# A change to a kernel

A Trainium2 kernel in raw Bass. Each change is traced through the code before it is run; then its result is given, and at the end why.

## The inputs

From the reference program:

~~~python
kernel_name = 'mk_adaln_attn_ffn_d1_seqx_r8_38d985'
~~~

The reference program's inputs, by name, type and shape:

~~~text
x: float32 [128, 32, 512]
itok_B_0_15: int32 [128]
itok_B_3_7: int32 [128]
L0_cond_weights: float32 [16, 32, 32]
L0_attn_w_qkv: float32 [1536, 512]
L0_attn_q_ln_w: float32 [512]
L0_attn_q_ln_b: float32 [512]
L0_attn_k_ln_w: float32 [512]
L0_attn_k_ln_b: float32 [512]
L0_attn_w_out: float32 [512, 512]
L0_cond2_weight: float32 [8, 512, 512]
L0_ffn_gate_w: float32 [512, 8]
L0_ffn_up_w: float32 [512, 1024]
L0_ffn_down_w: float32 [1024, 512]
L0_ffn_fc1_w: float32 [512, 256]
L0_ffn_fc2_w: float32 [256, 512]
L0_ffn_expert_w: float32 [256, 256]
L0_ffn_ln_gamma: float32 [512]
L0_ffn_ln_beta: float32 [512]
~~~

## The kernel

This version passes the check below. Parts that the changes do not touch are left out, as marked.

~~~python
from contextlib import ExitStack
import numpy as np
import concourse.bass as bass
from concourse import mybir
F32 = mybir.dt.float32
F32R = mybir.dt.float32r
BF16 = mybir.dt.bfloat16
I32 = mybir.dt.int32
U16 = mybir.dt.uint16
ALU = mybir.AluOpType
ACT = mybir.ActivationFunctionType
AX = mybir.AxisListType
P = 128
BATCHES, SEQ, DM = 128, 32, 512
TOKENS = BATCHES * SEQ
BPT = P // SEQ
TILES = TOKENS // P
KC = DM // P
# ... lines 19 to 23 left out
RP = P // ROWS
# ... lines 25 to 30 left out
FC = INNER // P
# ... lines 32 to 36 left out
UP_CHUNKS = KC * INNER // DM
ROUTE_CHUNKS = KC
CHUNKS = UP_CHUNKS + ROUTE_CHUNKS + FC
EARLY_GROUPS = 2
ROW_TILES, HALF = 2, P // 2
# ... lines 42 to 81 left out
def program(nc, x, style_ids, adapter_ids, style_w, wqkv, wo, qk_ln, w2, w_up, w_down, fc1t, expert,
# ... lines 83 to 100 left out
    def sem(name):
        return top.enter_context(nc.semaphore(name))
# ... lines 103 to 108 left out
    banks23, banks47 = psum("banks23", [P, 2, DM]), psum("banks47", [P, 2, DM])
    B5, B6 = (psum(f"bank{i}", [P, DM])[:, :] for i in (5, 6))
    pair = psum("pair", [P, 2, DM])
    B2, B3, B4, B7 = banks23[:, 0, :], banks23[:, 1, :], banks47[:, 0, :], banks47[:, 1, :]
# ... lines 113 to 125 left out
    w2t = tiles_in(loaded)("w2t", [P, KC, DM])
    loaded.close()
    w2_lo = sb("w2_lo", [P, KC, DM], F32R)
    w2_hi = sb("w2_hi", [P, KC, DM], F32R)
    xgT_hi = sb("xgT_hi", [P, DM], F32R)
    xgT_lo = sb("xgT_lo", [P, DM], F32R)
    xg = [sb(f"xg{i}", [P, DM]) for i in range(2)]
# ... lines 133 to 164 left out
    before = psb("before", [P, BATCHES])
    after = psb("after", [P, BATCHES])
# ... lines 167 to 184 left out
    k_hl = asb("k_hl", [P, 2, KC * P], BF16)
# ... lines 186 to 202 left out
    on = asb("on", [P, BPT, HG, HD])
# ... lines 204 to 209 left out
    TOK = GROUP * P
# ... lines 211 to 254 left out
    w_low = rsb("w_low", [P, DM], F32R)
    w_high = rsb("w_high", [P, DM], F32R)
# ... lines 257 to 261 left out
    w_raw = x1g[0]
    lnw = cst[:, C_BIAS:C_IDENT].rearrange("p (a n) -> p a n", a=2)
    route_f = [early_route[:, 0, :], early_route[:, 1, :], total[0], total[1]]
    s_style = sem("s_style")
    s_cst, s_ids, s_masks, s_qkln = sem("s_cst"), sem("s_ids"), sem("s_masks"), sem("s_qkln")
    s_fc1, s_fc2, s_lat, s_latc = sem("s_fc1"), sem("s_fc2"), sem("s_lat"), sem("s_latc")
    s_route, s_routec, s_kept = sem("s_route"), sem("s_routec"), sem("s_kept")
    s_stage = [sem(f"s_stage{i}") for i in range(4)]
    s_whi, s_wlo = sem("s_whi"), sem("s_wlo")
    s_t = sem("s_t")
    s_tp = sem("s_tp")
    s_tables = sem("s_tables")
    STEP_AT_RANK, STEP_FIRST, STEP_ONEHOT = 9, 21, 24
    a_x = [sem(f"a_load{i}") for i in range(XR)]
    a_rows = [sem(f"a_rows{i}") for i in range(XR)]
    a_store = [sem(f"a_store{i}") for i in range(2)]
    names = ("style", "h", "hhi", "hlo", "pq", "pk", "pv", "cq", "ck", "bn", "aggr", "eps", "neg", "rstd", "shift",
             "qn", "kn", "tq", "tk", "qT", "kT", "qhi", "qlo", "khi", "klo", "kx", "cv", "vhi",
             "vlo", "vx", "s", "sb", "max", "sub", "exp", "pT", "phi", "plo", "o", "rec",
             "on", "ot", "ohi", "olo", "r", "x1", "ones", "zero")
    A = {n: sem(f"a_{n}") for n in names}
    PER = {"bn": 2, "sb": 2, "on": 2, "kx": 16 * HPR, "vx": 16 * BPT}
    T = TILES
    LAG = 6
    LAST = T - LAG - 1
    EARLY = 5
    SHORT = 4
    def slot_up(m):
        return LAST + 1 + 2 * m
    def slot_down(m):
        return LAST + 2 + 2 * m
    def upto(e, name, i):
        if i >= 0:
            e.wait_ge(A[name], PER.get(name, 1) * (i + 1))
    r_raw, r_high, r_bank, r_low, r_kept = (sem(f"r_{n}") for n in ("raw", "high", "bank", "low", "kept"))
    m_gate, m_ghi, m_glo = sem("m_gate"), sem("m_ghi"), sem("m_glo")
    m_up = [sem("m_up_low"), sem("m_up_high")]
# ... lines 299 to 305 stand in the diff
    d_whi, d_wlo = sem("d_whi"), sem("d_wlo")
    f_ln, f_y = sem("f_ln"), sem("f_y")
    f_x1 = [sem(f"f_res{i}") for i in range(2)]
    f_out = [sem(f"f_out{i}") for i in range(2)]
    fn = ("word", "hi", "lo", "g", "gc", "gt", "gtc", "log", "best", "w", "u", "relu", "act", "uhi", "ulo", "rp", "dr", "route",
          "tot", "bn", "aggr", "eps", "rstd", "gam", "bet", "res")
    S = {n: sem(f"f_{n}_") for n in fn}
# ... lines 313 to 322 left out
    def in_halves(t):
        return LAG - 1 <= t < T - 2
    def half(banks, n):
        return banks[:, :, n * KC * HALF:(n + 1) * KC * HALF].rearrange("p g (c t) -> p c g t", c=KC)
    def whole(bank_):
        return bank_.rearrange("p (c g t) -> p c g t", c=KC, g=ROW_TILES)
    def slot_halved(s):
# ... lines 330 to 340 stand in the diff
        return min((BPT * GROUP * (m + 1) - 1 + (ADAPTERS - 1) * (BPT - 1)) // BPT, SLOTS - 1)
    with nc.Block() as block:
        @block.sync
        def _(e):
# ... lines 345 to 360 left out
            def store_route(c):
                e.wait_ge(s_routec, c + 1)
                e.dma_start(route_rows[:, c, :], route_f[c][:, :]).then_inc(s_kept, 16)
            store_route(0)
            e.dma_start(gate_raw[:, :, :], gate).then_inc(m_gate, 16)
# ... lines 366 to 372 stand in the diff
            def load_chunk(n):
                if n:
                    e.wait_ge(r_kept, 32 * n)
                if n < UP_CHUNKS:
                    half = DM * (n % 2)
                    src = w_up[:, n // 2, half:half + DM]
                elif n < UP_CHUNKS + ROUTE_CHUNKS:
                    e.wait_ge(s_kept, 16 * KC)
                    src = route_rows[:, n - UP_CHUNKS, :]
                else:
                    src = w_down[:, n - UP_CHUNKS - ROUTE_CHUNKS, :]
                e.dma_start(w_raw[:, :], src).then_inc(r_raw, 16)
            def keep_chunk(n):
                e.wait_ge(r_high, n + 1)
                e.dma_start(ffn_parts[0][n], w_high[:, :].bitcast(F32)).then_inc(r_kept, 16)
                e.wait_ge(r_low, n + 1)
                e.dma_start(ffn_parts[1][n], w_low[:, :].bitcast(F32)).then_inc(r_kept, 16)
            def load_y(m):
                rows = slice(TOK * m, TOK * m + TOK)
# ... lines 392 to 397 left out
                for c in range(KC):
                    for n in range(2):
                        cols = slice(DM * n + P * c, DM * n + P * c + P)
                        e.dma_start(yt[:, c, n, :], y_rows[rows, cols], transpose=True).then_inc(f_y, 16)
            def load_planes(j):
                m, c = j // KC, j % KC
                rows = slice(TOK * m, TOK * m + TOK)
# ... lines 405 to 410 left out
                for n in range(2):
                    cols = slice(DM * n + P * c, DM * n + P * c + P)
                    e.dma_start(planes[:, n, :], y_rows[rows, cols], transpose=True).then_inc(p_in, 16)
# ... lines 414 to 427 left out
            def spread_k(t):
                upto(e, "khi", t)
                upto(e, "klo", t)
                upto(e, "s", t - 1)
                src = k_hl if t < T - 1 else k_last
                for h in range(HPR):
                    e.dma_start(kx[h::HPR, h, :, :], src[h::HPR, :, :]).then_inc(A["kx"], 16)
            def spread_v(t):
# ... lines 436 to 438 left out
                for b in range(BPT):
                    rows = slice(SEQ * b, SEQ * b + SEQ)
                    e.dma_start(vx[rows, b, :, :, :], v_hl[t % VR][rows, :, :, :]).then_inc(A["vx"], 16)
            def store_x1(t):
                upto(e, "x1", t)
                e.dma_start(x1_rows[P * t:P * t + P, :], x1t[t % 2][:, :]).then_inc(a_store[t % 2], 16)
            for i in range(T - 1):
                if i >= 4:
                    spread_v(i - 3)
                if i >= 5:
# ... lines 449 to 473 stand in the diff
            upto(e, "tq", T - 2)
            load_back(0, 1, 0, 1)
            upto(e, "tk", T - 2)
            load_back(0, 1, 2, 3)
            spread_k(T - 2)
            upto(e, "tq", T - 1)
            load_back(0, 1, 1, 2)
            upto(e, "tk", T - 1)
# ... lines 482 to 485 left out
            spread_k(T - 1)
            spread_v(T - 2)
            store_x1(T - 4)
            load_w2(slot_up(0))
# ... lines 490 to 497 left out
            e.wait_ge(r_kept, 32 * CHUNKS)
# ... lines 499 to 506 left out
            for m in range(GROUPS):
                if m == 0:
                    for n in range(2):
                        e.wait_ge(a_store[n], 16 * (T // 2))
                    e.wait_ge(r_kept, 32 * CHUNKS)
# ... lines 512 to 514 left out
                if slot_down(m) < SLOTS:
                    load_w2(slot_down(m))
# ... lines 517 to 520 left out
                if slot_up(m + 1) < SLOTS:
                    load_w2(slot_up(m + 1))
# ... lines 523 to 527 left out
        def _(e):
            def style(t):
                e.wait_ge(a_x[t % XR], 16 * (t // XR + 1))
# ... lines 531 to 536 stand in the diff
                m.then_inc(A["h"], 1)
            def project(t, n, into, name):
                upto(e, "hlo", t)
                e.wait_ge(s_wlo, n + 1)
                hi, lo = h_hi[t % 2], h_lo[t % 2]
                for c in range(KC):
                    for k, (a, b) in enumerate(((hi, wqkv_hi), (hi, wqkv_lo), (lo, wqkv_hi))):
# ... lines 544 to 560 left out
                                         skip_group_check=True)
                m.then_inc(A["o"], 1)
# ... lines 563 to 572 stand in the diff
                            rows = slice(HALF * g, HALF * g + HALF)
                            dst = turned_values[:, g, :].rearrange("p (j b q) -> p j b q", j=ROW_TILES, b=BPT)
                            m = e.transpose(dst[:, :, b, :], on[rows, b, :, :].rearrange("p g d -> p (g d)"),
                                            ident[rows, rows])
                    else:
                        m = e.transpose(B4[:, P * b:P * b + P],
                                        on[:, b, :, :].rearrange("p g d -> p (g d)"), ident)
                m.then_inc(A["ot"], 1)
            def out_project(t):
                upto(e, "olo", t)
# ... lines 583 to 585 left out
                upto(e, "x1", t - 1)
                for j in range(BPT):
                    for k, (a, b) in enumerate(((o_hi, wo_hi), (o_hi, wo_lo), (o_lo, wo_hi))):
                        m = e.matmul(B6, a[:, j, :], b[:, j, :], start=(j == 0 and k == 0),
                                     stop=(j == BPT - 1 and k == 2))
                m.then_inc(A["r"], 1)
            def turn_qk(t, src, done, into, name):
                upto(e, done, t)
                e.wait_ge(s_masks, 16)
                for c in range(KC):
                    if in_halves(t):
                        for g in range(ROW_TILES):
                            rows = slice(HALF * g, HALF * g + HALF)
# ... lines 599 to 603 left out
            def scores(t):
                for n in ("qhi", "qlo", "kx"):
                    upto(e, n, t)
                upto(e, "on", t - 2)
                for c in range(KC):
                    for k, (a, n) in enumerate(((q_hi, 0), (q_lo, 0), (q_hi, 1))):
                        for j in range(BPT):
                            q = slice(SEQ * j, SEQ * j + SEQ)
                            for g in range(ROWS):
                                rows = slice(RP * g, RP * g + RP)
                                m = e.matmul(pair[q, g, P * c:P * c + P], a[rows, c, q],
                                             kx[rows, :, n, P * c + SEQ * j:P * c + SEQ * j + SEQ],
                                             start=(k == 0), stop=(k == 2), skip_group_check=True)
                m.then_inc(A["s"], 1)
            def turn_slot(s, into):
                e.wait_ge(d_x[s % 2], 16 * (s // 2 + 1))
                if s == 0:
# ... lines 621 to 634 stand in the diff
                m.then_inc(d_t, 1)
# ... lines 636 to 654 stand in the diff
                for m_ in range(LC):
                    for k in range(LC):
# ... lines 657 to 659 left out
            def make_route(c):
                e.wait_ge(s_latc, LC)
                e.wait_ge(s_fc2, 16)
                if c >= 2:
                    e.wait_ge(s_routec, c)
# ... lines 665 to 668 left out
            def y_ready(m):
                if m < EARLY_GROUPS:
                    e.wait_ge(p_back[m], 96 if m == 0 else 32)
                else:
                    e.wait_ge(S["lo"], KC * (m - EARLY_GROUPS + 1))
# ... lines 674 to 692 left out
            def up(m, f):
# ... lines 694 to 696 left out
                if n == 0:
                    e.wait_ge(m_up[0], 64)
                    e.wait_ge(d_mc, LAST + 1)
# ... lines 700 to 735 left out
            for j in range(BPT):
                q = slice(SEQ * j, SEQ * j + SEQ)
                e.matmul(B2[q, 0:TILES], cst[:, C_VAL:C_COL], at_rank[:, j::BPT], start=True, stop=True)
                m = e.matmul(B3[q, 0:TILES], style_of[:, :], at_rank[:, j::BPT], start=True, stop=True)
# ... lines 740 to 742 left out
            e.matmul(B4[:, 0:1], after[:, :], first[:, :], start=True, stop=True).then_inc(s_tp, 1)
            style(0)
            e.wait_ge(s_t, STEP_ONEHOT)
            for j in range(BPT):
                e.matmul(B5[SEQ * j:SEQ * j + SEQ, 0:SLOTS], row_of[:, :], onehot[:, j::BPT],
                         start=True, stop=True)
            e.matmul(B7[0:1, 0:SLOTS], idc[:, :], onehot[:, 0::BPT], start=True, stop=True) \
                .then_inc(s_tp, 1)
# ... lines 751 to 759 stand in the diff
                upto(e, "qhi", i - 2)
                upto(e, "qlo", i - 2)
                project(i, 1, B3, "pk")
            def project_v(i):
# ... lines 764 to 766 left out
                upto(e, "khi", i - 2)
                upto(e, "klo", i - 2)
                if i > LAG:
# ... lines 770 to 776 stand in the diff
                    upto(e, "cv", t + 1)
                turn_qk(t, kn[t % 2], "kn", k_at(t), "tk")
            for i in range(T - 1):
# ... lines 780 to 784 left out
                if i in (2, 3, 4):
                    make_route(i - 1)
# ... lines 787 to 796 stand in the diff
                    style(i + 1)
                if i >= 2:
                    scores(i - 2)
                if i >= LAG:
# ... lines 801 to 806 stand in the diff
            project_k(T - 1)
            project_v(T - 1)
            turn_slot(LAST, B7)
            turn_values(T - 5)
            turn_k(T - 2)
            turn_q(T - 2)
            scores(T - 3)
            adapt_slot(LAST, B2)
            e.wait_ge(d_tl, LAST + 1)
            turn_qk(T - 1, qn[(T - 1) % 2], "qn", q_at(T - 1), "tq")
            upto(e, "khi", T - 2)
            upto(e, "klo", T - 2)
            turn_qk(T - 1, kn[(T - 1) % 2], "kn", k_at(T - 1), "tk")
# ... lines 820 to 840 left out
            for m in range(GROUPS):
                ahead = m + 1 < GROUPS
                for f in range(first_up(m), FC):
# ... lines 844 to 852 left out
                    if f == slot_at(m)[1] and slot_up(m) < SLOTS:
                        if m:
                            e.wait_ge(S["route"], GROUP * m)
                        else:
                            upto(e, "qhi", T - 1)
                            upto(e, "qlo", T - 1)
                        adapt_slot(slot_up(m), B7)
                if ahead and m:
                    gate_products(m + 1)
                if slot_down(m) < SLOTS:
                    e.wait_ge(S["relu"], FC * m + FC - 1)
                    turn_slot(slot_down(m), B2)
                for t in range(GROUP):
# ... lines 866 to 870 left out
                    if t == 0 and slot_down(m) < SLOTS:
                        e.wait_ge(S["relu"], FC * m + FC)
                        adapt_slot(slot_down(m), B3)
        @block.scalar
        def _(e):
            def slot_in(s, bank_):
                e.wait_ge(d_t, s + 1)
                if s:
# ... lines 879 to 885 stand in the diff
                e.wait_ge(d_w2, 16 * (s + 1))
                if s:
                    e.wait_ge(d_m, s)
                e.activation(w2_hi[:, :, :], w2t[:, :, :], ACT.Copy).then_inc(d_whi, 1)
            def slot_out(s, bank_):
# ... lines 891 to 895 left out
                for n in range(2):
                    k = e.activation(ys[s % 2][:, n, :], halves(bank_, n), ACT.Copy)
                k.then_inc(d_mc, 1)
# ... lines 899 to 908 stand in the diff
            def fetch_up(ready, part, first_, last_):
                dst = (up_hi, up_lo)[part][:, first_:last_:2, :]
                e.dma_start(dst.bitcast(F32), ffn_parts[part][first_:last_:2].rearrange("c p n -> p c n")) \
                    .then_inc(ready, 16)
            def join_planes(j):
                e.wait_ge(p_in, 32 * (j + 1))
                if j:
                    e.wait_ge(p_low, j)
                e.activation(y_word[:, :].bitcast(U16).rearrange("p (t n) -> p t n", n=2),
                             planes[:, :, :].rearrange("p n t -> p t n"), ACT.Copy).then_inc(p_word, 1)
            def high_planes(j):
                e.wait_ge(p_word, j + 1)
                if j:
                    e.wait_ge(p_kept, 32 * j)
                e.activation(y_high[:, :], y_word[:, :], ACT.Copy).then_inc(p_high, 1)
            def join_y(m, c):
# ... lines 925 to 928 left out
                e.activation(words(m, c).bitcast(U16).rearrange("p (t n) -> p t n", n=2),
                             yt[:, c, :, :].rearrange("p n t -> p t n"), ACT.Copy).then_inc(S["word"], 1)
            def high_y(m, c):
                e.wait_ge(S["word"], KC * (m - EARLY_GROUPS) + c + 1)
                e.activation(yT_hi[m % 2][:, c, :], words(m, c), ACT.Copy).then_inc(S["hi"], 1)
            def gates_out(m):
# ... lines 935 to 937 left out
                e.activation(gates[:, :], B4[0:2 * EXPERTS, :], ACT.Copy).then_inc(S["gc"], 1)
# ... lines 939 to 941 left out
            def high_probs(t):
                upto(e, "pT", t)
                upto(e, "o", t - 1)
                e.activation(p_hi[:, :], probsT[:, :], ACT.Copy).then_inc(A["phi"], 1)
            def high_o(t):
# ... lines 947 to 953 left out
                e.activation(dst, at, ACT.Copy).then_inc(A["ohi"], 1)
            def high_h(t):
                upto(e, "h", t)
                upto(e, "pv", t - 2)
                e.activation(h_hi[t % 2][:, :, :], B6.rearrange("p (c t) -> p c t", c=KC), ACT.Copy) \
                    .then_inc(A["hhi"], 1)
            def high_weights(n):
                e.wait_ge(s_stage[n], 16)
                dst = wqkv_hi[:, n] if n < 3 else wo_hi[:, :, :]
                e.activation(dst, stage[n][:, :, :], ACT.Copy).then_inc(s_whi, 1)
            def keep_lat(m_):
                e.wait_ge(s_lat, m_ + 1)
                e.activation(latT[:, m_, :], pair[:, m_, :], ACT.Copy).then_inc(s_latc, 1)
            def keep_route(c):
                e.wait_ge(s_route, c + 1)
                e.activation(route_f[c][:, :], route_bank(c), ACT.Copy).then_inc(s_routec, 1)
# ... lines 970 to 975 left out
            keep_route(0)
            high_weights(2)
# ... lines 978 to 985 stand in the diff
                m.then_inc(A["qT"], 1)
            def scale_k(t):
                upto(e, "tk", t)
                for c in range(KC):
                    m = e.activation(k_at(t)[:, c, :, :], k_at(t)[:, c, :, :], ACT.Identity,
                                     bias=qkln[:, 3 * KC + c:3 * KC + c + 1],
                                     scale=qkln[:, 2 * KC + c:2 * KC + c + 1])
                m.then_inc(A["kT"], 1)
            def high_q(t):
                upto(e, "qT", t)
                upto(e, "s", t - 1)
                e.activation(q_hi[:, :, :].rearrange("p c (g t) -> p c g t", g=ROW_TILES), q_at(t), ACT.Copy) \
                    .then_inc(A["qhi"], 1)
            def high_k(t, dst):
                upto(e, "kT", t)
                if t < T - 1:
                    upto(e, "kx", t - 1)
                else:
                    e.wait_ge(r_kept, 32 * CHUNKS)
                e.activation(whole(dst[:, 0, :]), k_at(t), ACT.Copy).then_inc(A["khi"], 1)
            def high_v(t):
                upto(e, "cv", t)
                upto(e, "vx", t - VR)
                e.activation(v_hl[t % VR][:, 0, :, 0:HD],
                             vf[t % 2][:, :].rearrange("p (h d) -> p h d", h=HEADS),
                             ACT.Copy).then_inc(A["vhi"], 1)
            def normalize(t):
                upto(e, "shift", t)
                for n in range(2):
                    b = (qn, kn)[n][t % 2]
                    e.activation(b[:, :], b[:, :], ACT.Identity, bias=shift[t % 2][:, n:n + 1],
                                 scale=rstd[t % 2][:, n:n + 1]).then_inc(A[("qn", "kn")[n]], 1)
            for i in range(T - 1):
                if i < SHORT:
# ... lines 1020 to 1049 stand in the diff
                    high_k(i - 1, k_hl)
                if i >= LAG:
# ... lines 1052 to 1057 stand in the diff
                    e.wait_ge(S["ulo"], n - 1)
                e.activation(act[n % 2][:, :], (B2, B3)[n % 2], ACT.Relu).then_inc(S["relu"], 1)
            def high_u(n):
                e.wait_ge(S["act"], n + 1)
                e.activation(u_hi[n % FC][:, :], act[n % 2][:, :], ACT.Copy).then_inc(S["uhi"], 1)
            def square(n):
                e.wait_ge(S["relu"], n + 1)
                e.activation(act[n % 2][:, :], act[n % 2][:, :], ACT.Square).then_inc(S["act"], 1)
# ... lines 1066 to 1072 stand in the diff
            fetch_up(m_up[0], 1, 0, 4)
            normalize(T - 2)
# ... lines 1075 to 1077 left out
            slot_in(LAST, B7)
            high_o(T - 5)
            scale_k(T - 2)
            high_k(T - 2, k_hl)
            high_v(T - 1)
            normalize(T - 1)
            scale_q(T - 2)
            high_q(T - 2)
            soft_exp(T - 3)
            scale_k(T - 1)
            high_k(T - 1, k_last)
            high_o(T - 4)
            high_probs(T - 3)
            slot_out(LAST, B2)
            scale_q(T - 1)
# ... lines 1093 to 1125 left out
            for m in range(GROUPS):
# ... lines 1127 to 1148 left out
                if down_slot:
                    high_w2(slot_down(m))
                    slot_in(slot_down(m), B2)
                for t in range(GROUP):
# ... lines 1153 to 1157 left out
                    e.activation(total[n % 2][:, :], (B6, B7)[n % 2], ACT.Identity,
                                 scale=weight[m % 2][:, t:t + 1]).then_inc(S["route"], 1)
                    if t == 0 and down_slot:
                        slot_out(slot_down(m), B3)
                    if m == 0 and t == 1:
                        gates_out(1)
                    if t == 1 and slot_up(m + 1) < SLOTS:
                        high_w2(slot_up(m + 1))
        @block.vector
        def _(e):
            def clip(t, src, dst, name):
                e.tensor_scalar(dst, src, CLIP, -CLIP, ALU.min, ALU.max).then_inc(A[name], 1)
# ... lines 1170 to 1176 stand in the diff
                    e.wait_ge(d_m, s)
# ... lines 1178 to 1184 stand in the diff
                upto(e, "s", t)
                upto(e, "pT", t - 1)
# ... lines 1187 to 1190 left out
                upto(e, "sb", t)
                upto(e, "sub", t - 1)
# ... lines 1193 to 1205 stand in the diff
            def divide(t):
                upto(e, "o", t)
# ... lines 1208 to 1216 left out
            def add_x(t):
# ... lines 1218 to 1220 left out
                e.tensor_tensor(x1t[t % 2][:, :], B6, xt[t % XR][:, :], ALU.add).then_inc(A["x1"], 1)
            def low_planes(j):
                e.wait_ge(p_high, j + 1)
                if j:
                    e.wait_ge(p_kept, 32 * j)
                e.tensor_tensor(y_low[:, :], y_word[:, :], y_high[:, :].bitcast(F32), ALU.subtract).then_inc(p_low, 1)
            def low_y(m, c):
                e.wait_ge(S["hi"], KC * (m - EARLY_GROUPS) + c + 1)
                e.tensor_tensor(yT_lo[m % 2][:, c, :], words(m, c), yT_hi[m % 2][:, c, :].bitcast(F32),
                                ALU.subtract).then_inc(S["lo"], 1)
# ... lines 1231 to 1243 left out
            def low_h(t):
                upto(e, "hhi", t)
                upto(e, "pv", t - 2)
                e.tensor_tensor(h_lo[t % 2][:, :, :], B6.rearrange("p (c t) -> p c t", c=KC),
                                h_hi[t % 2][:, :, :].bitcast(F32), ALU.subtract).then_inc(A["hlo"], 1)
# ... lines 1249 to 1252 left out
            def low_o(t):
                upto(e, "ohi", t)
                upto(e, "r", t - 1)
                hi, lo = o_hi[:, :, :].bitcast(F32), o_lo[:, :, :]
                if values_halved(t):
                    hi, lo = (v.rearrange("p (g j) t -> p g (j t)", g=ROW_TILES) for v in (hi, lo))
                    at = turned_values
                else:
                    hi, lo = (v.rearrange("p j (b q) -> p j b q", b=BPT) for v in (hi, lo))
                    at = B4.rearrange("p (b j q) -> p j b q", b=BPT, j=BPT)
                e.tensor_tensor(lo, at, hi, ALU.subtract).then_inc(A["olo"], 1)
# ... lines 1264 to 1299 left out
            def low_weights(n):
                e.wait_ge(s_whi, n + 1)
                hi, dst = (wqkv_hi[:, n], wqkv_lo[:, n]) if n < 3 else (wo_hi[:, :, :], wo_lo[:, :, :])
                e.tensor_tensor(dst, stage[n][:, :, :], hi.bitcast(F32), ALU.subtract).then_inc(s_wlo, 1)
# ... lines 1304 to 1325 left out
            def take_k(t):
                upto(e, "pk", t)
                upto(e, "tk", t - 2)
                clip(t, B3, kn[t % 2][:, :], "ck")
            def take_v(t):
# ... lines 1331 to 1333 left out
                clip(t, B5, vf[t % 2][:, :], "cv")
# ... lines 1335 to 1339 left out
            for i in range(T - 1):
# ... lines 1341 to 1343 left out
                    divide(i - 4)
                take_q(i)
# ... lines 1346 to 1372 stand in the diff
                    e.wait_ge(m_ghi, 1)
                    e.tensor_tensor(gate_hl[:, :, 1, :], gate_raw[:, :, :], gate_hl[:, :, 0, :].bitcast(F32),
                                    ALU.subtract).then_inc(m_glo, 1)
# ... lines 1376 to 1378 left out
                    .then_inc(S["act"], 1)
            turn_probs(T - 4)
# ... lines 1381 to 1386 stand in the diff
            aggregate(T - 1)
            take_v(T - 1)
            low_slot(LAST, B7)
            low_o(T - 5)
            low_k(T - 2, k_hl)
            bias_max(T - 3)
            low_q(T - 2)
# ... lines 1394 to 1397 left out
            low_k(T - 1, k_last)
# ... lines 1399 to 1401 left out
            low_q(T - 1)
# ... lines 1403 to 1414 left out
            for m in range(GROUPS):
# ... lines 1416 to 1424 left out
                for t in range(GROUP):
# ... lines 1426 to 1440 left out
                    e.scalar_tensor_tensor(total[b][:, :], total[b][:, :], fmv[b][:, 0:1], lnw[:, 0, :],
                                           ALU.subtract, ALU.mult).then_inc(S["gam"], 1)
# ... lines 1443 to 1452 left out
        def _(e):
# ... lines 1454 to 1461 left out
            def rows(idx, i):
# ... lines 1463 to 1467 left out
            def gather_style(t):
                e.indirect_dma_start(out=style_rows[t % XR][:, :], out_offset=None, in_=style_w,
                                     in_offset=rows(style_idx, t)).then_inc(a_rows[t % XR], 16)
# ... lines 1471 to 1491 left out
            for n in range(2):
                e.memset(xg[n][:, :], 0.0).then_inc(d_zero, 1)
# ... lines 1494 to 1507 left out
            def subtract_max(t):
                upto(e, "max", t)
                e.tensor_tensor(probs[:, :, :], probs[:, :, :],
                                row_max[:, :].rearrange("p (h o) -> p h o", o=1)
                                .broadcast_to([P, HEADS, SEQ]), ALU.subtract).then_inc(A["sub"], 1)
            def low_w2(s):
                e.wait_ge(d_whi, s + 1)
                e.tensor_tensor(w2_lo[:, :, :], w2t[:, :, :], w2_hi[:, :, :].bitcast(F32),
                                ALU.subtract).then_inc(d_wlo, 1)
            def low_probs(t):
                upto(e, "phi", t)
                upto(e, "o", t - 1)
                e.tensor_tensor(p_lo[:, :], probsT[:, :], p_hi[:, :], ALU.subtract).then_inc(A["plo"], 1)
# ... lines 1521 to 1534 left out
            def low_v(t):
                upto(e, "vhi", t)
                upto(e, "vx", t - VR)
                e.tensor_tensor(v_hl[t % VR][:, 1, :, 0:HD],
                                vf[t % 2][:, :].rearrange("p (h d) -> p h d", h=HEADS),
                                v_hl[t % VR][:, 0, :, 0:HD], ALU.subtract).then_inc(A["vlo"], 1)
# ... lines 1541 to 1672 left out
~~~

## The check

Each version is built for the chip and then run in the instruction-level simulator with its race detector on. The run must end, and the outputs must be finite and agree with the reference within bounds. A version can fail by a data race, a semaphore race, a deadlock, NaN or inf, wrong values, a read of memory that it has not written, or a refusal by the build. The simulator fills memory that was never written with NaN and refuses most reads of bytes that still belong to an earlier tile.

## Change 1, to the kernel above

~~~diff
--- before.py
+++ after.py
@@ -299,7 +299,6 @@
     m_route, m_down = sem("m_route"), sem("m_down")
     p_in, p_word, p_high, p_low, p_kept = (sem(f"p_{n}") for n in ("in", "word", "high", "low", "kept"))
     p_back = [sem("p_back0"), sem("p_back1")]
-    d_wl = sem("d_wl")
     d_zero, d_w2, d_x = sem("d_zero"), sem("d_w2"), [sem("d_x0"), sem("d_x1")]
     d_y = [sem("d_y0"), sem("d_y1")]
     d_t, d_tc, d_tl, d_m, d_mc = sem("d_t"), sem("d_tc"), sem("d_tl"), sem("d_m"), sem("d_mc")
@@ -330,11 +329,12 @@
         return s < LAST
     def values_halved(t):
         return slot_halved(t + 4 - LAG) and t + 4 >= LAG
-    turned_values = banks47[:, :, KC * HALF:2 * KC * HALF]
+    turned_slot = half(banks23, 0)
+    turned_values = banks23[:, :, KC * HALF:2 * KC * HALF]
     def q_at(t):
-        return half(banks23, 0) if in_halves(t) else whole(B7 if t == T - 1 else B3)
+        return half(banks47, 0) if in_halves(t) else whole(B7 if t == T - 1 else B3)
     def k_at(t):
-        return half(banks23, 1) if in_halves(t) else whole(B4 if t < 3 else B5)
+        return half(banks47, 1) if in_halves(t) else whole(B4 if t < 3 else B5)
     def route_bank(c):
         return pair[:, 0, :] if c == 0 else B7
     def last_slot(m):
@@ -366,7 +366,7 @@
             e.wait_ge(s_tables, 2)
             def load_w2(s):
                 if s:
-                    e.wait_ge(d_wl, s)
+                    e.wait_ge(d_wlo, s)
                 adapter = e.value_load(slot_adapter[0:1, s:s + 1], min_val=0, max_val=ADAPTERS - 1)
                 e.dma_start(w2t[:, :, :].rearrange("p (o c) n -> p o (c n)", o=1),
                             w2[:, bass.ds(adapter, 1), :]).then_inc(d_w2, 16)
@@ -449,25 +449,28 @@
                     store_x1(i - 5)
                 if i in (3, 4, 5):
                     store_route(i - 2)
+                if in_halves(i - 2):
+                    spread_k(i - 2)
                 if 0 <= i - 5 < CHUNKS:
                     keep_chunk(i - 5)
+                if 0 <= i - 4 < CHUNKS:
+                    load_chunk(i - 4)
+                if i >= 5:
+                    load_w2(i - 5)
                 if i >= T - 8:
                     keep_planes(i - T + 8)
                 if i >= T - 9:
                     load_planes(i - T + 9)
-                if 0 <= i - 4 < CHUNKS:
-                    load_chunk(i - 4)
-                if i >= 5:
-                    load_w2(i - 5)
                 if i == 1:
                     e.wait_ge(A["ones"], 2 * VR)
                     e.wait_ge(A["zero"], 2)
                 if i == 2:
                     spread_v(0)
-                if i >= 1:
+                if i >= 1 and not in_halves(i - 1):
                     spread_k(i - 1)
             spread_v(T - 4)
             store_x1(T - 6)
+            spread_k(T - 3)
             upto(e, "x1", T - 6)
             load_back(0, 0, 0, 3)
             keep_planes(EARLY_GROUPS * KC - 1)
@@ -531,6 +534,8 @@
                 upto(e, "style", t)
                 upto(e, "x1", t - 6)
                 upto(e, "hlo", t - 1)
+                if t > 5:
+                    e.wait_ge(r_low, min(t - 5, CHUNKS))
                 for c in range(KC):
                     m = e.matmul(B6[:, P * c:P * c + P], xt[t % XR][:, P * c:P * c + P],
                                  style_bd[t % 2][:, :, :].rearrange("p j d -> p (j d)"), start=True, stop=True)
@@ -563,10 +568,11 @@
             def turn_values(t):
                 upto(e, "on", t)
                 upto(e, "olo", t - 1)
-                if t:
-                    e.wait_ge(r_low, min(t, CHUNKS))
-                if t + 4 > LAG:
-                    e.wait_ge(d_tl, min(t + 4 - LAG, LAST))
+                if values_halved(t):
+                    upto(e, "ck", t + 4)
+                elif t == T - 5:
+                    upto(e, "qlo", T - 3)
+                    upto(e, "klo", T - 3)
                 for b in range(BPT):
                     if values_halved(t):
                         for g in range(ROW_TILES):
@@ -621,14 +627,17 @@
                     e.wait_ge(s_routec, KC)
                 elif s <= LAST:
                     e.wait_ge(d_tl, s)
-                if s <= LAST:
+                if slot_halved(s):
+                    upto(e, "ck", s + LAG)
                     upto(e, "olo", s + LAG - 5)
-                    e.wait_ge(r_low, min(s + LAG - 4, CHUNKS))
+                elif s == LAST:
+                    upto(e, "qlo", T - 3)
+                    upto(e, "klo", T - 3)
                 for c in range(KC):
                     if slot_halved(s):
                         for g in range(ROW_TILES):
                             rows = slice(HALF * g, HALF * g + HALF)
-                            m = e.transpose(half(banks47, 0)[:, c, g, :], xg[s % 2][rows, P * c:P * c + P],
+                            m = e.transpose(turned_slot[:, c, g, :], xg[s % 2][rows, P * c:P * c + P],
                                             ident[rows, rows])
                     else:
                         m = e.transpose(into[:, P * c:P * c + P], xg[s % 2][:, P * c:P * c + P], ident)
@@ -636,19 +645,18 @@
             def adapt_slot(s, into):
                 e.wait_ge(d_tc, s + 1)
                 e.wait_ge(d_whi, s + 1)
-                e.wait_ge(d_wlo, s + 1)
                 if s <= LAST:
                     upto(e, "cv" if s < LAST else "cq", s + LAG)
                     if s:
                         e.wait_ge(d_mc, s)
-                pairs = [(xgT_hi, w2_lo, c) for c in range(KC)]
-                pairs += [(xgT_hi, w2_hi, c) for c in range(KC)] + [(xgT_lo, w2_hi, c) for c in range(KC)]
+                pairs = [(xgT_hi, w2_hi, c) for c in range(KC)]
+                pairs += [(xgT_lo, w2_hi, c) for c in range(KC)] + [(xgT_hi, w2_lo, c) for c in range(KC)]
                 for k, (a, b, c) in enumerate(pairs):
+                    if k == KC:
+                        e.wait_ge(d_tl, s + 1)
                     if k == 2 * KC:
-                        e.wait_ge(d_tl, s + 1)
+                        e.wait_ge(d_wlo, s + 1)
                     m = e.matmul(into, a[:, P * c:P * c + P], b[:, c, :], start=(k == 0), stop=(k == len(pairs) - 1))
-                    if k == KC - 1:
-                        m.then_inc(d_wl, 1)
                 m.then_inc(d_m, 1)
             def latent():
                 e.wait_ge(s_fc1, 32)
@@ -751,9 +759,9 @@
             make_route(0)
             def project_q(i):
                 upto(e, "cq", i - 1)
-                if in_halves(i - 2):
-                    upto(e, "qlo", i - 2)
-                    upto(e, "klo", i - 2)
+                if i > LAG:
+                    e.wait_ge(d_tl, i - LAG)
+                    upto(e, "olo", i - 5)
                 project(i, 0, B2, "pq")
             def project_k(i):
                 upto(e, "ck", i - 1)
@@ -770,7 +778,13 @@
                     e.wait_ge(d_mc, i - LAG)
                 project(i, 2, B5, "pv")
             def turn_q(t):
-                upto(e, "ck", t + 1)
+                if in_halves(t):
+                    upto(e, "qlo", t - 1)
+                    upto(e, "klo", t - 1)
+                    upto(e, "olo", 1)
+                    e.wait_ge(s_routec, KC)
+                else:
+                    upto(e, "ck", t + 1)
                 turn_qk(t, qn[t % 2], "qn", q_at(t), "tq")
             def turn_k(t):
                 if t > 2 and not in_halves(t):
@@ -787,10 +801,10 @@
                 project_k(i)
                 project_v(i)
                 if i >= LAG:
-                    turn_slot(i - LAG, banks47)
+                    turn_slot(i - LAG, banks23)
                 if i >= 4:
                     turn_values(i - 4)
-                if i >= 1:
+                if i >= 1 and not in_halves(i - 1):
                     turn_q(i - 1)
                     turn_k(i - 1)
                 if i >= SHORT:
@@ -801,6 +815,9 @@
                     adapt_slot(i - LAG, B5)
                 if i >= 4:
                     out_project(i - 4)
+                if in_halves(i - 1):
+                    turn_q(i - 1)
+                    turn_k(i - 1)
                 if i >= 3:
                     values(i - 3)
             project_q(T - 1)
@@ -879,7 +896,7 @@
                     e.wait_ge(d_m, s)
                 if slot_halved(s):
                     upto(e, "ot", s + LAG - 4)
-                    e.activation(whole(xgT_hi[:, :]), half(banks47, 0), ACT.Copy).then_inc(d_tc, 1)
+                    e.activation(whole(xgT_hi[:, :]), turned_slot, ACT.Copy).then_inc(d_tc, 1)
                 else:
                     e.activation(xgT_hi[:, :], bank_, ACT.Copy).then_inc(d_tc, 1)
             def high_w2(s):
@@ -899,10 +916,8 @@
             def high_chunk(n):
                 e.wait_ge(r_raw, 16 * (n + 1))
                 e.activation(w_high[:, :], w_raw[:, :], ACT.Copy).then_inc(r_high, 1)
-                upto(e, "olo", n)
-                if n + 5 > LAG:
-                    e.wait_ge(d_tl, n + 5 - LAG)
-                e.activation(B4, w_raw[:, :], ACT.Copy).then_inc(r_bank, 1)
+                upto(e, "x1", n)
+                e.activation(B6, w_raw[:, :], ACT.Copy).then_inc(r_bank, 1)
             def fetch(ready, dst, part, first_, count):
                 e.dma_start(dst.bitcast(F32), ffn_parts[part][first_:first_ + count].rearrange("c p n -> p c n")) \
                     .then_inc(ready, 16)
@@ -978,8 +993,6 @@
             e.wait_ge(s_qkln, 16)
             def scale_q(t):
                 upto(e, "tq", t)
-                if in_halves(t):
-                    upto(e, "tk", t)
                 for c in range(KC):
                     m = e.activation(q_at(t)[:, c, :, :], q_at(t)[:, c, :, :], ACT.Identity,
                                      bias=qkln[:, KC + c:KC + c + 1], scale=qkln[:, c:c + 1])
@@ -1020,30 +1033,32 @@
                     high_h(i + 1)
                 if i == 0:
                     high_weights(3)
+                if i in (2, 3, 4):
+                    keep_route(i - 1)
+                if 0 <= i - 5 < CHUNKS:
+                    high_chunk(i - 5)
                 if i >= 3:
                     high_probs(i - 3)
-                if i in (2, 3, 4):
-                    keep_route(i - 1)
                 if i == 2:
                     e.wait_ge(m_gate, 16)
                     e.activation(gate_hl[:, :, 0, :], gate_raw[:, :, :], ACT.Copy).then_inc(m_ghi, 1)
-                if 0 <= i - 5 < CHUNKS:
-                    high_chunk(i - 5)
-                if i >= T - 8:
-                    join_planes(i - T + 8)
-                    high_planes(i - T + 8)
-                if i >= LAG:
-                    high_w2(i - LAG)
-                if i >= 1:
+                if i == LAG:
+                    high_w2(0)
+                if i >= 1 and not in_halves(i - 1):
                     normalize(i - 1)
                 if i >= LAG:
-                    slot_in(i - LAG, banks47)
+                    slot_in(i - LAG, banks23)
                 if i >= 4:
                     high_o(i - 4)
                 high_v(i)
                 if i >= SHORT:
                     high_h(i + 1)
-                if i >= 1:
+                if i >= T - 8:
+                    join_planes(i - T + 8)
+                    high_planes(i - T + 8)
+                if in_halves(i - 1):
+                    normalize(i - 1)
+                elif i >= 1:
                     scale_q(i - 1)
                     scale_k(i - 1)
                     high_q(i - 1)
@@ -1052,6 +1067,12 @@
                     slot_out(i - LAG, B5)
                 if i >= 2:
                     soft_exp(i - 2)
+                if in_halves(i - 1):
+                    scale_k(i - 1)
+                    scale_q(i - 1)
+                    high_k(i - 1, k_hl)
+                    high_q(i - 1)
+                    high_w2(i + 1 - LAG)
             def relu(n):
                 e.wait_ge(S["u"], n + 1)
                 if n >= 2:
@@ -1066,7 +1087,6 @@
             high_probs(T - 4)
             join_planes(EARLY_GROUPS * KC - 1)
             high_planes(EARLY_GROUPS * KC - 1)
-            high_w2(LAST)
             e.wait_ge(r_kept, 32 * CHUNKS)
             upto(e, "pq", T - 1)
             fetch_up(m_up[0], 0, 0, 4)
@@ -1170,7 +1190,7 @@
             def low_chunk(n):
                 e.wait_ge(r_high, n + 1)
                 e.wait_ge(r_bank, n + 1)
-                e.tensor_tensor(w_low[:, :], B4, w_high[:, :].bitcast(F32), ALU.subtract).then_inc(r_low, 1)
+                e.tensor_tensor(w_low[:, :], B6, w_high[:, :].bitcast(F32), ALU.subtract).then_inc(r_low, 1)
             def low_slot(s, bank_):
                 e.wait_ge(d_tc, s + 1)
                 if s:
@@ -1178,7 +1198,7 @@
                 hi, lo = xgT_hi[:, :].bitcast(F32), xgT_lo[:, :]
                 if slot_halved(s):
                     upto(e, "ohi", s + LAG - 4)
-                    e.tensor_tensor(whole(lo), half(banks47, 0), whole(hi), ALU.subtract).then_inc(d_tl, 1)
+                    e.tensor_tensor(whole(lo), turned_slot, whole(hi), ALU.subtract).then_inc(d_tl, 1)
                 else:
                     e.tensor_tensor(lo, bank_, hi, ALU.subtract).then_inc(d_tl, 1)
             def bias_max(t):
@@ -1193,13 +1213,13 @@
                 e.tensor_reduce(row_max[:, :], probs[:, :, :], AX.X, ALU.max).then_inc(A["max"], 1)
             def low_q(t):
                 upto(e, "qhi", t)
-                if in_halves(t):
-                    upto(e, "khi", t)
                 upto(e, "s", t - 1)
                 parts = [q[:, :, :].rearrange("p c (g t) -> p c g t", g=ROW_TILES) for q in (q_hi, q_lo)]
                 e.tensor_tensor(parts[1], q_at(t), parts[0], ALU.subtract).then_inc(A["qlo"], 1)
             def low_k(t, dst):
                 upto(e, "khi", t)
+                if in_halves(t):
+                    upto(e, "qhi", t)
                 if t < T - 1:
                     upto(e, "kx", t - 1)
                 e.tensor_tensor(whole(dst[:, 1, :]), k_at(t), whole(dst[:, 0, :]), ALU.subtract).then_inc(A["klo"], 1)
@@ -1346,27 +1366,30 @@
                 if i < SHORT:
                     low_h(i + 1)
                 stats_of(i, 0, qn, "cq")
-                if 0 <= i - 5 < CHUNKS:
-                    low_chunk(i - 5)
-                if i >= T - 8:
-                    low_planes(i - T + 8)
+                if in_halves(i - 2):
+                    low_k(i - 2, k_hl)
+                    low_q(i - 2)
                 take_k(i)
                 stats_of(i, 1, kn, "ck")
                 aggregate(i)
+                if 0 <= i - 5 < CHUNKS:
+                    low_chunk(i - 5)
                 take_v(i)
                 if i == 0:
                     low_weights(3)
                 if i >= LAG:
-                    low_slot(i - LAG, banks47)
+                    low_slot(i - LAG, banks23)
                 if i >= 4:
                     low_o(i - 4)
                 if i >= SHORT:
                     low_h(i + 1)
                 if i >= 2:
                     bias_max(i - 2)
-                if i >= 1:
+                if i >= 1 and not in_halves(i - 1):
                     low_q(i - 1)
                     low_k(i - 1, k_hl)
+                if i >= T - 8:
+                    low_planes(i - T + 8)
                 if i >= 4:
                     add_x(i - 4)
                 if i == 2:
@@ -1381,6 +1404,8 @@
             divide(T - 5)
             take_q(T - 1)
             stats_of(T - 1, 0, qn, "cq")
+            low_k(T - 3, k_hl)
+            low_q(T - 3)
             low_planes(EARLY_GROUPS * KC - 1)
             take_k(T - 1)
             stats_of(T - 1, 1, kn, "ck")
~~~

### Trace

1. Hunks in order.
- `d_wl` is removed; `load_w2` waits on `d_wlo`.
- `turned_slot` and `turned_values` move to `banks23` (B2, B3); halved `q_at`, `k_at` move to `banks47` (B4, B7).
- Sync loop: halved `spread_k` runs at `i - 2`; `load_chunk`, `load_w2` move up; `spread_k(T - 3)` joins the tail.
- `style` gains a wait on `r_low` (B6).
- `turn_values`, `turn_slot`: new waits on `ck`, `qlo`, `klo`.
- `adapt_slot`: pairs reordered, `d_tl` at k=4, `d_wlo` at k=8.
- `project_q` waits on `d_tl`, `olo`; `turn_q` on `qlo`, `klo`, `olo`, `s_routec`; halved turns move after `out_project`.
- `high_chunk`, `low_chunk` stage through B6, behind `x1`.
- `scale_q` loses its `tk` wait; Scalar loop reordered, `high_w2` one trip early, tail `high_w2(LAST)` removed.
- `low_q` loses `khi`, `low_k` gains `qhi`; Vector loop reordered, tail gains `low_k`, `low_q` of T-3.

2. Numbers. T=32, LAG=6, LAST=25, KC=4, loops i=0..30. `in_halves` holds for t=5..29, `slot_halved` for s=0..24, `values_halved` for t=2..26. The Trainium skill, page "PSUM — Partial Sum Buffer", states that two engines on one bank and quadrant collide even on different columns, that matmuls complete in program order, and that the Scalar, Vector and GpSimd queues are strict FIFO.

3. Are the calls complete? `high_w2(0)` at i=6, then `high_w2(i - 5)` for i=6..30 gives s=1..25, so LAST is covered once. `low_k`/`low_q`: unhalved t=0..4 at i=1..5, halved t=5..28 at i=7..30, t=29 in the tail, then 30, 31. `spread_k` follows the same sequence. Turns and `normalize` cover t=0..29 once each. All counters keep ascending order.

4. `w2t`, `w2_hi`, `w2_lo`. Can `load_w2(s)` overwrite `w2t` early? `d_wlo >= s` follows `low_w2(s-1)`, which waited `d_whi >= s`, so both readers are done. `high_w2(s)` waits `d_m >= s` before writing `w2_hi`. `low_w2(s)` waits `d_whi >= s+1`, which lies behind `d_m >= s`, so the last read of `w2_lo` in `adapt_slot(s-1)` is complete. Cycle test at i=10: `high_w2(5)` at the end of Scalar trip 10 needs `adapt_slot(4)` (Tensor trip 10) and `load_w2(5)` (Sync trip 10, needing `low_w2(4)`, after `high_w2(4)` in trip 9). The GpSimd call order is left out; at trip 6, `high_w2(0)` still sits before `slot_in(0)`.

5. B2, B3 in trip i≥6. Sequence: `project_q` B2, `project_k` B3, `turn_slot`, `turn_values`, `slot_in`, `high_o`, `low_slot`, `low_o`. `turn_slot(s)` waits `ck` of s+6=i; `take_k(i)` follows `take_q(i)` on Vector, so both projections are read. `slot_in` waits `ot` of i-4, after both transposes. `low_slot` waits `ohi` of i-4, after both Scalar reads. `project_q(i+1)` waits `d_tl >= i-5` and `olo` of i-4, both trip i. At i=7: `d_tl >= 1`, `olo` of 2. `project_k` follows it in the Tensor queue. Unhalved `turn_q(4)` writes B3 in trip 5; `project_k(6)` waits `qhi`, `qlo` of 4, and `turn_slot(0)` comes later. These banks are closed.

6. B4, B7, first halved use. `turn_q(5)` at the end of trip 6 waits `klo` of 4, `olo` of 1 (last unhalved `turn_values` in B4) and `s_routec >= 4` (B7). In trips 4 and 5 `turn_values(0)`, `(1)` write B4; `k_at` used B4 up to t=2. `turn_values(0)` in trip 4 keeps the relation it had before, with `project_v(4)` waiting `klo` of 2 ahead of it.

7. The removed `tk` wait in `scale_q`. Halved Scalar order is `scale_k`, `scale_q`, `high_k`, `high_q`. `scale_k(t)` waits `tk`, and in the loop `turn_k` follows `turn_q`, so all Tensor writes have finished before any Scalar access. `low_k` waits `khi` and `qhi`, and `low_q` follows it, so Vector starts after Scalar ends. `turn_q(t+1)` waits `qlo`, `klo` of t, and `turn_k(t+1)` is behind it. For t=30 in the tail the banks are B3 and B5, separate.

8. Tail on B4, B7. `turn_slot(25, B7)` and `turn_values(27)` (unhalved, B4) wait `qlo`, `klo` of 29. These come from the Vector tail after `take_q(31)`. `project_q(31)` needs `d_tl >= 25`, `olo` of 26, both from trip 30. `project_k(31)` waits `qlo` of 29, which needs `qhi` of 29 at the end of Scalar trip 30 and `s` of 28 in Tensor trip 30; all are reachable. `spread_k(29)` waits `klo` of 29, and `low_k(29)` waits `kx` of 28 from Sync trip 30. `scores(29)` follows.

9. B6, three users. In trip i: `style(i+1)` writes, `high_h`, `low_h` read, `out_project(i-4)` writes, `add_x(i-4)` reads. Then `high_chunk(n)` with n=(i+1)-5=i-4 waits `x1` of n, the same `add_x`. `low_chunk(n)` waits `r_bank`. The next Tensor write is `style(t)` with t=i+2, waiting `r_low >= t-5 = n+1`. For n=0: `add_x(0)` in trip 4, chunk in trip 5, `style(6)` waits `r_low >= 1`; SHORT=4 puts it late in trip 5. `out_project(1)` follows `style(6)` in the Tensor queue. Could `style(5)` still be live when chunk 0 writes? `out_project(0)` must follow `low_h(5)`; its wait lines 583 to 585 are left out, but `upto(e, "olo", 0)` precedes `low_h(5)` on Vector, so that unchanged guard is not printed. The hazard predates the change, and `x1` of 0 lies behind it: `add_x(0)` follows `low_h(5)` on Vector, whose `hhi` wait covers `high_h(5)`.

10. Cycle through the top of the Scalar trip. `high_chunk(i-5)` needs `r_raw` from `load_chunk(i-5)` in Sync trip i-1, and `x1` of i-5 at the end of Vector trip i-1. Sync trip i-1 first runs `spread_k(i-3)`, needing `low_k(i-3)` early in Vector trip i-1, which needs the end of Scalar trip i-2. `keep_chunk(i-6)` needs `low_chunk` in Vector trip i-1. `add_x(i-5)` needs `out_project` in Tensor trip i-1, behind `scores(i-3)`, which needs `kx` of i-3. `spread_k(i-2)` in Sync trip i sits after `spread_v(i-3)` and `store_x1(i-5)`; these depend on trip i-1 or earlier work. No wait points forward.

11. `w_high`, `w_low` reuse: `high_chunk(n)` waits `r_raw`, behind `r_kept >= 32n`, so the stores of chunk n-1 have landed. `k_hl`: `high_k(t)` waits `kx` of t-1, issued in Sync trip t+1, the same trip number in which `high_k(t)` ends the Scalar trip. `q_hi`: `high_q(t)` waits `s` of t-1. `normalize(i-1)` precedes `soft_exp`, and `turn_q(i-1)` waits on `qn`. `qn[t % 2]` is rewritten behind `tq`/`tk` of t-2, issued at the end of trip t-1; `take_k(t)` waits there, and that turn needs `low_q(t-3)` from Vector trip t-1, which is earlier.

12. Planes: `join_planes(j)` is late in Scalar trip i, `low_planes(j)` late in Vector trip i, `keep_planes(j)` in Sync trip i after `spread_k`, `load_w2`. Sync trip i+1 needs nothing earlier than that, and trip i compute needs `spread_v(i-3)`, `spread_k(i-2)` and `load_w2(i-5)`, all ahead of it.

13. Weighing. No printed line leaves a bank conflict, a miscount or a cycle. The sum in `adapt_slot` only changes order. The riskiest new access is the Scalar write `e.activation(B6, w_raw[:, :], ACT.Copy)`, closed by `upto(e, "x1", n)` before and `e.wait_ge(r_low, min(t - 5, CHUNKS))` after. The unprinted GpSimd order of `low_w2` is the remaining exposure, as a deadlock. The forecast is a pass.

Verdict before the run: it passes the check (chance of passing: 70 in 100).

### Result

The version failed with a data race.

~~~text
RaceCondition: Single-core race (core 0)
WRITE(w2t) without proper synchronization with prior op READ(w2_lo) which is PE instruction #1175, but this WRITE is only synchronized with PE instructions through #1038. The current op is SDMA packets on HWDGE queue of SP (qSPDynamicHW) engines 0,1,2,3,4,5,6,7,8,9,10,11,12,13,14,15 (#63 on engine 0).
Prior Instruction I-2889 :  PE Matmult wait:S[d_wlo]>=1 out=[dt.float32@bank5_set:[[512, 128], [1, 512]]] in=[dt.float32r@w2_lo_set:[[2048, 128], [1, 512]], dt.float32r@xgT_hi_set:[[512, 128], [1, 128]]] start_tensor_calc=False stop_tensor_calc=False tile_size=(128, 128) tile_position=(0, 0) 
Current Instruction I-183 :  SP DMACopy out=[dt.float32@w2t_set:[[2048, 128], [1, 2048]], R64[SP_bcreg0_lo:SP_bcreg0_hi]] in=[dt.float32@in_w2_set:R[SP_tmp_181][[16384, 128], [1, 2048]], R64[SP_bcreg0_lo:SP_bcreg0_hi]] queue=qSPDynamicHW mode=Copy oob_is_err=True cce_op=AluOpType.bypass single_packet=False ant_dge_precooked=True  update:S[d_w2]+=16
~~~

## Trying a fix

The message sets the SP queue's write of `w2t` against a PE matmul reading `w2_lo` into bank5 after `S[d_wlo]>=1`: `adapt_slot(0, B5)`, k = 8, against `load_w2(1)`. PE #1175 is that read; the write is ordered only through #1038. The tiles share bytes: `loaded.close()` stands between the allocations of `w2t` and `w2_lo`, so `low_w2` subtracts in place. Step 4 treated them as separate. `d_wlo >= s` marks the remainder as written, not consumed. The removed `d_wl` marked its last read, and the reordered pairs now read `w2_lo` at k = 8..11, the end of the group. A repair that keeps this pair order and the shared bytes must hold the load behind k = 11. `d_m` already counts that matmul, so no extra semaphore or restored pair order is needed. All printed loads go through `load_w2`.

~~~diff
--- before.py
+++ after.py
@@ -367,5 +367,5 @@
             def load_w2(s):
                 if s:
-                    e.wait_ge(d_wlo, s)
+                    e.wait_ge(d_m, s)
                 adapter = e.value_load(slot_adapter[0:1, s:s + 1], min_val=0, max_val=ADAPTERS - 1)
                 e.dma_start(w2t[:, :, :].rearrange("p (o c) n -> p o (c n)", o=1),
~~~

`d_m >= s` follows every product of slot s-1 and, through its waits, both reads of `w2t`. The new risk is a cycle: `high_w2(i - 5)` ends Scalar trip i and now needs `adapt_slot(i - 6)` of Tensor trip i. That needs `slot_in`, `low_slot` and `spread_k(i - 2)`, all placed ahead. Planes follow the load in Sync, but their inputs come from the previous trip. The left-out GpSimd order and later faults hidden by this early stop remain. Chance of passing: 76 in 100.

The patched version passed the check.

The run confirms that waiting on `d_m` removes the reported race and that no deadlock or wrong value follows; the patched version was not run on a chip. It cures the fault and adds no more order than needed, since k = 11 is the last read of `w2_lo`. The high-first pair order stays. Given up is any overlap of the next load with the products. No other printed place needs mending. Two sentences of the try need correcting. `high_w2(i - 5)` already waited on `d_m` before the patch; what is new is that `load_w2(i - 5)` holds the Sync queue until `adapt_slot(i - 6)` is done. And only the planes that `join_planes` reads in trip i were loaded in the previous trip: `keep_planes(i - T + 8)` takes the index that `join_planes` and `low_planes` work on in the same trip i.

## Why change 1 failed

The rule comes from this code: a load into `w2t` must follow every matmul that reads the previous `w2_lo`, because the two buffers share SBUF bytes. The passing kernel ensured that with `d_wl`, incremented at `k == KC - 1`, the last of the four `w2_lo` matmuls while those pairs stood first.

A chip is exposed too (not run): the Trainium skill, page "Trainium Architecture — The Big Picture", calls unsynchronised access to the same memory a real hazard. Here the matmuls could read the next adapter's raw weights as the low part.

The trace in hindsight. Step 4 went wrong: "`d_wlo >= s` follows `low_w2(s-1)`, which waited `d_whi >= s`, so both readers are done." It counted readers by the name `w2t` and missed the matmuls of `adapt_slot`.

Two printed places showed it. `loaded.close()` stands between the allocations of `w2t` and `w2_lo`, which have equal shapes. And the removed `d_wl` made a load of `w2t` wait on matmuls that read only `xgT_hi` and `w2_lo`, a wait that the readers of `w2t` by name would not need. Step 1 listed the removal, and no step asked what it had guarded.

Step 13 is right that "The sum in `adapt_slot` only changes order", but the same hunk also dropped the increment that guarded the reload. The step is false where it calls the GpSimd order of `low_w2` the remaining exposure and forecasts a pass. The B6 write was not the riskiest access. The patched version passed with that write and the left-out GpSimd order unchanged.

To carry over. When a change replaces the wait in front of a DMA load, state what the old wait guarded, and check the allocation lines for a buffer created after a `close()` that may hold the same bytes under another name. The new wait, together with the waits that the queue has already passed, must follow every earlier compute read and write of those bytes by other engines, under either name.
